# A change to a kernel

A Trainium2 kernel in raw Bass. Each change is traced through the code before it is run; then its result is given, and at the end why.

## The kernel

This version passes the check below. Lines that stand in the diff are not repeated here, as marked.

~~~python
from contextlib import ExitStack
import numpy as np
import concourse.bass as bass
from concourse import mybir
F32 = mybir.dt.float32
F32R = mybir.dt.float32r
I32 = mybir.dt.int32
ALU = mybir.AluOpType
ACT = mybir.ActivationFunctionType
P = 128
D = 128
TABLES = 26
F = TABLES + 1
# ... lines 14 to 26 stand in the diff
FEATS = 2
FPAD = 32
BATCH = 8
BATCHES = 4
WIDTH = 3
RECTS = [(3, 5), (6, 8), (9, 11), (12, 14), (15, 18), (18, 20), (21, 24), (24, 26), (1, 2)]
RECT_AT = [sum(x[1] for x in RECTS[:n]) for n in range(len(RECTS))]
ZP_CHUNKS = 4
# ... lines 35 to 51 stand in the diff
        def sb(name, shape, dt=F32):
            return ctx.enter_context(nc.sbuf_tensor(name, shape, dt))
        def lo(name, shape):
            at = (nc.sbuf_base + 31) // 32 * 32
            part = ctx.enter_context(nc.sbuf_tensor(name, shape, F32R, align_bytes=32))
            return part, nc.alloc_sbuf_tensor_at(f"{name}_before", shape, F32, offset=at)
        def pb(name, shape):
            return ctx.enter_context(nc.psum_tensor(name, shape, F32))
# ... lines 60 to 68 stand in the diff
        hot = sb("hot", [P, HOTS, UNIT, HALF], F32R)
        dense = sb("dense", [P, HALF])
# ... lines 71 to 87 stand in the diff
        ps_gram = [pb(f"ps_gram{i}", [P, BATCH, P]) for i in range(2)]
        ps_mlp = [pb(f"ps_mlp{i}", [P, 512]) for i in range(2)]
        constants_set = sem("constants_set")
        ident_ready = sem("ident_ready")
        row_no_ready = sem("row_no_ready")
# ... lines 93 to 99 stand in the diff
        rows_landed = [sem(f"rows_landed{n}") for n in range(TURNS)]
        ids_row_landed = [sem(f"ids_row_landed{i}") for i in range(IDS)]
        dense_landed, dense_put = sem("dense_landed"), sem("dense_put")
        hot_built, hot_free = sem("hot_built"), sem("hot_free")
        turned, emptied = sem("turned"), sem("emptied")
        unstaged = sem("unstaged")
        gram_done = sem("gram_done")
# ... lines 107 to 114 stand in the diff
        def feature(t, first, stop):
            return feat[t % FEATS][:].rearrange("d (c j f) -> d f j c", j=4, f=FPAD)[:, first:stop, :, :]
        def by_group(x):
            return x.rearrange("d f (j c) -> d f j c", j=4)
        @block.sync
        def _(sp):
# ... lines 121 to 133 stand in the diff
                sp.dma_start(dense[:], dense_t[:, h * HALF:(h + 1) * HALF]).then_inc(dense_landed, 16)
            def pack(t):
                h = t // 2
                if t % 2 == 0:
                    if h >= 2:
                        sp.wait_ge(mlp_done, OUTS * (h - 2) + HID1 // P)
                    sp.dma_start(zp[h % 2][:, ZP_CHUNKS - 1, :], dense_t[:, h * HALF:(h + 1) * HALF]
                                 ).then_inc(packed_dense[h % 2], 16)
                sp.wait_ge(z_by_act, BATCHES * (t + 1))
                sp.wait_ge(z_by_dve, BATCHES * (t + 1))
                q = 32 * (t % 4)
                for (g, height), at in zip(RECTS, RECT_AT):
# ... lines 146 to 176 stand in the diff
            pool.wait_ge(ids_landed, 16)
            for t in range(TILES):
                for n, group in enumerate(GROUPS):
                    if t >= 1:
                        pool.wait_ge(turned, TURNS * (t - 1) + n + 1)
                    for f in group:
                        nc.gpsimd.indirect_dma_start(
                            rows[:, f, :], None, gathered[f],
                            bass.IndirectOffsetOnAxis(ap=ids_now[:, t, f:f + 1], axis=0),
                        ).then_inc(rows_landed[n], 16)
        @block.tensor
        def _(pe):
            def bank_free(at):
                if at >= 2:
                    pe.wait_ge(emptied, at - 1)
            def turn(t, n):
                if t >= TILES:
                    return
                at = FEAT_AT["tile", t, n]
                pe.wait_ge(rows_landed[n], 16 * len(GROUPS[n]) * (t + 1))
                bank_free(at)
                for k, f in enumerate(GROUPS[n]):
                    mm = nc.tensor.transpose(ps_feat[at % 2][:, k * P:(k + 1) * P], rows[:, f, :], ident[:])
                mm.then_inc(turned, 1)
            def look_up(h, p):
                if h >= HALVES:
                    return
                at = FEAT_AT["pair", h, p]
                bank_free(at)
                for k in range(2):
# ... lines 207 to 229 stand in the diff
                    if t < FEATS:
                        pe.wait_ge(pads_ready, FEATS)
                at = BATCHES * t + b
                if at >= 2:
                    pe.wait_ge(z_by_act, at - 1)
                    pe.wait_ge(z_by_dve, at - 1)
                for c in range(BATCH):
                    four = x[:, P * (BATCH * b + c):P * (BATCH * b + c + 1)]
# ... lines 238 to 265 stand in the diff
                if h == 0:
                    pe.wait_ge(biases_landed, 16 * 3)
                at = OUTS * h + OUTS - 1
                pe.wait_ge(mlp_copied, at)
                for c in range(HID2 // P):
                    mm = nc.tensor.matmul(ps_mlp[at % 2][0:1, 0:HALF], w3_sb[:, c:c + 1], hid2[:, c, :],
                                          start=(c == 0), stop=(c == HID2 // P - 1))
                mm.then_inc(mlp_done, 1)
            def even(t):
# ... lines 275 to 304 stand in the diff
            products(TILES - 1, 0)
            layer2(late, 0)
            products(TILES - 1, 1)
# ... lines 308 to 325 stand in the diff
            at = BATCHES * t + b
            eng.wait_ge(gram_done, at + 1)
            if t >= 4 and b == 0:
                eng.wait_ge(packed[t % 4], PACK * (t // 4))
            q = 32 * (t % 4)
            for j in js:
                op = copy(z[q:q + 32, :, 32 * j + BATCH * b:32 * j + BATCH * (b + 1)],
                          ps_gram[at % 2][32 * j:32 * (j + 1), :, F * j + 1:F * (j + 1)].rearrange("p c g -> p g c"))
            op.then_inc(done, 1)
        @block.scalar
        def _(act):
            copy = nc.scalar.copy
            def empty_turn(t, n):
                if t >= TILES:
                    return
                at = FEAT_AT["tile", t, n]
                act.wait_ge(turned, TURNS * t + n + 1)
                if t >= FEATS and n == 0:
                    act.wait_ge(gram_done, BATCHES * (t - FEATS + 1))
                group = GROUPS[n]
                copy(feature(t, group.start, group.stop),
                     by_group(ps_feat[at % 2][:, 0:P * len(group)].rearrange("d (f s) -> d f s", s=P))
                     ).then_inc(emptied, 1)
            def empty_pair(h, p):
# ... lines 350 to 356 stand in the diff
                copy(feature(2 * h, GATHERED + 2 * p, GATHERED + 2 * p + 2), by_group(two[:, :, 0:P]))
                if p == 0 and h >= 1:
                    act.wait_ge(unstaged, h)
# ... lines 360 to 374 stand in the diff
                at = OUTS * h + n
                if n == 0 and h == 0:
                    act.wait_ge(biases_landed, 16 * 3)
# ... lines 378 to 385 stand in the diff
                at = OUTS * h + HID1 // P + n
                act.wait_ge(mlp_done, at + 1)
                nc.scalar.activation(hid2[:, n, :], ps_mlp[at % 2][:, 0:HALF], ACT.Relu,
                                     bias=b2_sb[:, n:n + 1]).then_inc(mlp_copied, 1)
            def store_y(h):
                if h < 0:
                    return
                at = OUTS * h + OUTS - 1
                act.wait_ge(mlp_done, at + 1)
                if h > 0:
                    act.wait_ge(y_written, 16 * h)
                copy(y[:], ps_mlp[at % 2][0:1, 0:HALF]).then_inc(mlp_copied, 1)
                act.wait_ge(mlp_copied, at + 1)
                act.dma_start(out[h * HALF:(h + 1) * HALF, :].rearrange("b o -> o b"), y[:]).then_inc(y_written, 16)
            def even(t):
# ... lines 401 to 496 stand in the diff
                    return
                dve.wait_ge(dense_landed, 16 * (t // 2 + 1))
                if t >= FEATS:
                    dve.wait_ge(gram_done, BATCHES * (t - FEATS + 1))
                copy(feature(t, TABLES, F)[:, 0, :, :],
                     dense[:, P * (t % 2):P * (t % 2 + 1)].rearrange("d (j c) -> d j c", j=4)).then_inc(dense_put, 1)
            def unstage(t):
                dve.wait_ge(emptied, FEAT_AT["pair", t // 2, PAIRS - 1] + 1)
                if t >= FEATS:
                    dve.wait_ge(gram_done, BATCHES * (t - FEATS + 1))
# ... lines 507 to 579 stand in the diff
    row = np.full((F, F), -1)
    row[i, j] = row[j, i] = np.arange(len(i))
    done = set()
    for (first, height), at in zip(RECTS, RECT_AT):
        for c in range(WIDTH):
            g = first + c
            if g in done:
                continue
            done.add(g)
            n = min(g, height)
            w[at:at + n, c] = w1[row[order[:n], order[g]]]
    w[:, ZP_CHUNKS - 1] = w1[len(i):]
    return w
def kernel(**inputs):
    import concourse.bacc as bacc
# ... lines 595 to 601 stand in the diff
    arrays["in_ids_gathered"] = np.ascontiguousarray(
        x["ids"][:, gathered].reshape(TILES, P, GATHERED).transpose(1, 0, 2).reshape(P, TILES * GATHERED))
    arrays["in_ids_kept"] = np.ascontiguousarray(x["ids"][:, kept].T)
    for f in range(TABLES):
        arrays[f"in_tbl_{f}"] = tables[f]
    arrays["in_w1"] = lay_out_w1(x["W_top1"], order)
    arrays["in_b1"] = np.ascontiguousarray(x["b_top1"].reshape(-1, P).T)
    arrays["in_w2"] = x["W_top2"]
    arrays["in_b2"] = np.ascontiguousarray(x["b_top2"].reshape(-1, P).T)
    arrays["in_w3"] = np.ascontiguousarray(x["W_top3"].reshape(-1, P).T)
    nc = bacc.Bacc("TRN2", target_bir_lowering=False, num_devices=1)
    aps = {k: nc.dram_tensor(k, a.shape, mybir.dt.from_np(a.dtype), kind="ExternalInput").ap()
           for k, a in arrays.items()}
    out = nc.dram_tensor("out_y", (x["ids"].shape[0], 1), F32, kind="ExternalOutput").ap()
    bass_dlrm_tower(nc, aps["in_dense_t"], aps["in_ids_gathered"], aps["in_ids_kept"],
                    [aps[f"in_tbl_{f}"] for f in gathered], [aps[f"in_tbl_{f}"] for f in kept],
                    aps["in_w1"], aps["in_b1"], aps["in_w2"], aps["in_b2"], aps["in_w3"], out)
    r = run_bass_kernel_spmd(nc, [arrays], core_ids=[0])
    return r.results[0]["out_y"]
~~~

## The check

Each version is built for the chip and then run in the instruction-level simulator with its race detector on. The run must end, and the outputs must be finite and agree with the reference within bounds. A version can fail by a data race, a semaphore race, a deadlock, NaN or inf, wrong values, a read of memory that it has not written, or a refusal by the build. The simulator fills memory that was never written with NaN and refuses most reads of bytes that still belong to an earlier tile.

## Change 1, to the kernel above

~~~diff
--- before.py
+++ after.py
@@ -14,13 +14,17 @@
 HID1, HID2 = 512, 256
 HALF = 2 * P
 TILES, HALVES = 16, 8
-KEPT = 8
-CHUNKS, VROWS = 8, 125
-UNIT = 4
-UNITS = CHUNKS // UNIT
-HOTS = 4
+VROWS = 125
+CHUNKS = [8] * 8 + [10] * 2
+KEPT = len(CHUNKS)
+CHUNK_AT = [sum(CHUNKS[:n]) for n in range(KEPT + 1)]
+UNIT = 2
+UNITS = CHUNK_AT[KEPT] // UNIT
+HOTS = 8
 PAIRS = KEPT // 2
 IDS = 3
+SIZES = sorted(set(CHUNKS))
+ROW_NO_AT = {n: sum(SIZES[:i]) for i, n in enumerate(SIZES)}
 GATHERED = TABLES - KEPT
 GROUPS = [range(f, min(f + 4, GATHERED)) for f in range(0, GATHERED, 4)]
 TURNS = len(GROUPS)
@@ -35,17 +39,24 @@
 PACK = 16 * len(RECTS)
 OUTS = 7
 def feat_turns():
-    order = [("pair", 0, 0)]
-    for t in range(TILES):
+    order = [("tile", 0, n) for n in range(TURNS)] + [("pair", 0, 0), ("pair", 0, 1)]
+    for n in range(TURNS):
+        order += [("tile", 1, n)]
+        if n + 2 < PAIRS:
+            order += [("pair", 0, n + 2)]
+    order += [("pair", 1, 0), ("pair", 1, 1)]
+    for t in range(2, TILES):
         h = t // 2
         if t % 2 == 0:
-            order += [("tile", t, 0), ("pair", h, 1), ("tile", t, 1), ("pair", h, 2), ("tile", t, 2),
-                      ("tile", t, 3), ("pair", h, 3), ("tile", t, 4)]
+            order += [("tile", t, 0), ("pair", h, 2), ("tile", t, 1), ("pair", h, 3), ("tile", t, 2),
+                      ("tile", t, 3), ("pair", h, 4)]
         else:
             order += [("tile", t, n) for n in range(TURNS)]
             if h + 1 < HALVES:
-                order.append(("pair", h + 1, 0))
+                order += [("pair", h + 1, 0), ("pair", h + 1, 1)]
     return {x: n for n, x in enumerate(order)}
+def units_before(h, n):
+    return UNITS * h + CHUNK_AT[n] // UNIT
 FEAT_AT = feat_turns()
 def bass_dlrm_tower(nc, dense_t, ids_gathered, ids_kept, gathered, kept, w1, b1, w2, b2, w3, out):
     with ExitStack() as ctx:
@@ -60,9 +71,9 @@
         def sem(name):
             return ctx.enter_context(nc.semaphore(name))
         ident = sb("ident", [P, P])
-        row_int, row_no = sb("row_int", [P, CHUNKS], I32), sb("row_no", [P, CHUNKS])
-        table_hi = sb("table_hi", [VROWS, KEPT, CHUNKS, D], F32R)
-        table_lo, table = lo("table_lo", [VROWS, KEPT, CHUNKS, D])
+        row_int, row_no = sb("row_int", [P, sum(SIZES)], I32), sb("row_no", [P, sum(SIZES)])
+        table_hi = sb("table_hi", [VROWS, CHUNK_AT[KEPT], D], F32R)
+        table_lo, table = lo("table_lo", [VROWS, CHUNK_AT[KEPT], D])
         ids_now = sb("ids_now", [P, TILES, GATHERED], I32)
         rows = sb("rows", [P, GATHERED, D])
         ids_row = sb("ids_row", [P, IDS, 2, HALF], I32)
@@ -71,17 +82,13 @@
         feat = [sb(f"feat{i}", [P, P * FPAD]) for i in range(FEATS)]
         stage = sb("stage", [P, KEPT, P])
         z = sb("z", [P, TABLES, P])
-        zp_hi = sb("zp_hi", [P, ZP_CHUNKS, HALF], F32R)
-        zp_lo, zp = zip(*[lo(f"zp_lo{i}", [P, ZP_CHUNKS, HALF]) for i in range(2)])
-        w1_hi = sb("w1_hi", [P, ZP_CHUNKS, HID1], F32R)
-        w1_lo, w1_sb = lo("w1_lo", [P, ZP_CHUNKS, HID1])
-        w2_hi = sb("w2_hi", [P, HID1 // P, HID2], F32R)
-        w2_lo, w2_sb = lo("w2_lo", [P, HID1 // P, HID2])
+        zp = [sb(f"zp{i}", [P, ZP_CHUNKS, HALF]) for i in range(2)]
+        w1_sb = sb("w1_sb", [P, ZP_CHUNKS, HID1])
+        w2_sb = sb("w2_sb", [P, HID1 // P, HID2])
         w3_sb = sb("w3_sb", [P, HID2 // P])
         b1_sb = sb("b1_sb", [P, HID1 // P])
         b2_sb = sb("b2_sb", [P, HID2 // P])
-        hid1_hi = sb("hid1_hi", [P, HID1 // P, HALF], F32R)
-        hid1_lo, hid1 = lo("hid1_lo", [P, HID1 // P, HALF])
+        hid1 = sb("hid1", [P, HID1 // P, HALF])
         hid2 = sb("hid2", [P, HID2 // P, HALF])
         y = sb("y", [1, HALF])
         ps_feat = [pb(f"ps_feat{i}", [P, 512]) for i in range(2)]
@@ -93,7 +100,6 @@
         pads_ready = sem("pads_ready")
         weights_landed = sem("weights_landed")
         biases_landed = sem("biases_landed")
-        weights_hi, weights_split = sem("weights_hi"), sem("weights_split")
         table_landed = [sem(f"table_landed{n}") for n in range(KEPT)]
         hi_ready, lo_ready = sem("hi_ready"), sem("lo_ready")
         ids_landed = sem("ids_landed")
@@ -107,8 +113,6 @@
         z_by_act, z_by_dve = sem("z_by_act"), sem("z_by_dve")
         packed = [sem(f"packed{i}") for i in range(4)]
         packed_dense = [sem(f"packed_dense{i}") for i in range(2)]
-        zp_hi_ready, zp_lo_ready = sem("zp_hi_ready"), sem("zp_lo_ready")
-        hid1_hi_ready, hid1_lo_ready = sem("hid1_hi_ready"), sem("hid1_lo_ready")
         mlp_done, mlp_copied = sem("mlp_done"), sem("mlp_copied")
         y_written = sem("y_written")
         block = ctx.enter_context(nc.Block())
@@ -121,13 +125,13 @@
             def load_ids_row(h, p):
                 at = PAIRS * h + p
                 if at >= IDS:
-                    sp.wait_ge(hot_built, 2 * UNITS * (at - IDS + 1))
+                    sp.wait_ge(hot_built, units_before((at - IDS) // PAIRS, 2 * ((at - IDS) % PAIRS) + 2))
                 sp.dma_start(ids_row[:, at % IDS, :, :],
                              ids_kept[2 * p:2 * p + 2, h * HALF:(h + 1) * HALF].partition_broadcast(P)
                              ).then_inc(ids_row_landed[at % IDS], 16)
             def load_table(n):
-                sp.dma_start(table[:, n, :, :].rearrange("p c d -> p (c d)"),
-                             kept[n].rearrange("(p c) d -> p (c d)", c=CHUNKS)).then_inc(table_landed[n], 16)
+                sp.dma_start(table[:, CHUNK_AT[n]:CHUNK_AT[n + 1], :].rearrange("p c d -> p (c d)"),
+                             kept[n].rearrange("(p c) d -> p (c d)", c=CHUNKS[n])).then_inc(table_landed[n], 16)
             def load_dense(h):
                 if h > 0:
                     sp.wait_ge(dense_put, 2 * h)
@@ -146,31 +150,33 @@
                     sp.dma_start(zp[h % 2][at:at + height, 0:WIDTH, P * (t % 2):P * (t % 2 + 1)],
                                  z[q:q + height, g - 1:g - 1 + WIDTH, :]).then_inc(packed[t % 4], 16)
             sp.dma_start(ids_now[:].rearrange("p t f -> p (t f)"), ids_gathered).then_inc(ids_landed, 16)
-            load_ids_row(0, 0)
-            for n in range(KEPT):
-                load_table(n)
-                if n < IDS - 1:
-                    load_ids_row(0, n + 1)
+            for p in range(PAIRS):
+                load_ids_row(0, p)
+                load_table(2 * p)
+                load_table(2 * p + 1)
             load_dense(0)
             sp.dma_start(w1_sb[:], w1).then_inc(weights_landed, 16)
             sp.dma_start(w2_sb[:], w2.rearrange("(k p) m -> p k m", p=P)).then_inc(weights_landed, 16)
             sp.dma_start(w3_sb[:], w3).then_inc(biases_landed, 16)
             sp.dma_start(b1_sb[:], b1).then_inc(biases_landed, 16)
             sp.dma_start(b2_sb[:], b2).then_inc(biases_landed, 16)
-            load_ids_row(0, 3)
             for t in range(TILES + 2):
                 h = t // 2
+                if t % 2 == 0 and 0 < h < HALVES:
+                    load_ids_row(h, 4)
                 if t >= 2:
                     pack(t - 2)
                 if t % 2 == 0 and h + 1 < HALVES:
                     load_ids_row(h + 1, 0)
                 if t % 2 == 1 and h + 1 < HALVES:
-                    for p in range(1, PAIRS):
+                    for p in range(1, 4):
                         load_ids_row(h + 1, p)
                     load_dense(h + 1)
         @block.gpsimd
         def _(pool):
-            nc.gpsimd.iota(row_int[:], [[1, CHUNKS]], base=0, channel_multiplier=CHUNKS).then_inc(row_no_ready, 1)
+            for n in SIZES:
+                nc.gpsimd.iota(row_int[:, ROW_NO_AT[n]:ROW_NO_AT[n] + n], [[1, n]], base=0, channel_multiplier=n
+                               ).then_inc(row_no_ready, 1)
             pool.wait_ge(constants_set, 1)
             nc.gpsimd.affine_select(out=ident[:], in_=ident[:], compare_op=ALU.not_equal, fill=1.0, base=0,
                                     pattern=[[-1, P]], channel_multiplier=1).then_inc(ident_ready, 1)
@@ -207,23 +213,23 @@
                     n = 2 * p + k
                     if h == 0:
                         pe.wait_ge(lo_ready, n + 1)
-                    for half in range(UNITS):
-                        u = UNITS * (KEPT * h + n) + half
+                    for i in range(CHUNKS[n] // UNIT):
+                        u = units_before(h, n) + i
                         pe.wait_ge(hot_built, u + 1)
                         for c in range(UNIT):
-                            ch = UNIT * half + c
+                            ch = UNIT * i + c
                             for part in (table_hi, table_lo):
                                 mm = nc.tensor.matmul(ps_feat[at % 2][:, k * HALF:(k + 1) * HALF],
-                                                      part[:, n, ch, :], hot[0:VROWS, u % HOTS, c, :],
+                                                      part[:, CHUNK_AT[n] + ch, :], hot[0:VROWS, u % HOTS, c, :],
                                                       start=(ch == 0 and part is table_hi),
-                                                      stop=(ch == CHUNKS - 1 and part is table_lo))
+                                                      stop=(ch == CHUNKS[n] - 1 and part is table_lo))
                         mm.then_inc(hot_free, 1)
             def products(t, b):
                 if t < 0 or t >= TILES:
                     return
                 x = feat[t % FEATS]
                 if b == 0:
-                    pe.wait_ge(emptied, FEAT_AT["tile", t, TURNS - 1] + 1)
+                    pe.wait_ge(emptied, max(FEAT_AT["tile", t, TURNS - 1], FEAT_AT["pair", t // 2, PAIRS - 1]) + 1)
                     pe.wait_ge(dense_put, t + 1)
                     if t % 2 == 1:
                         pe.wait_ge(unstaged, t // 2 + 1)
@@ -238,28 +244,33 @@
                     mm = nc.tensor.matmul(ps_gram[at % 2][:, c, 0:4 * F], four,
                                           four.rearrange("d (j f) -> d j f", f=FPAD)[:, :, 0:F], start=True, stop=True)
                 mm.then_inc(gram_done, 1)
-            def split_matmuls(at, w_hi, w_lo, x_hi, x_lo, n):
+            def layer1(h, n):
+                if h < 0:
+                    return
+                at = OUTS * h + n
+                if n == 0:
+                    for t in (2 * h, 2 * h + 1):
+                        pe.wait_ge(packed[t % 4], PACK * (t // 4 + 1))
+                    pe.wait_ge(packed_dense[h % 2], 16 * (h // 2 + 1))
+                    if h == 0:
+                        pe.wait_ge(weights_landed, 16 * 2)
                 if at >= 2:
                     pe.wait_ge(mlp_copied, at - 1)
                 for c in range(ZP_CHUNKS):
-                    for k, (w, x) in enumerate([(w_hi, x_hi), (w_hi, x_lo), (w_lo, x_hi)]):
-                        mm = nc.tensor.matmul(ps_mlp[at % 2][:, 0:HALF], w[:, c, n * P:(n + 1) * P], x[:, c, :],
-                                              start=(c == 0 and k == 0), stop=(c == ZP_CHUNKS - 1 and k == 2))
+                    mm = nc.tensor.matmul(ps_mlp[at % 2][:, 0:HALF], w1_sb[:, c, n * P:(n + 1) * P], zp[h % 2][:, c, :],
+                                          start=(c == 0), stop=(c == ZP_CHUNKS - 1))
                 mm.then_inc(mlp_done, 1)
-            def layer1(h, n):
-                if h < 0:
-                    return
-                if n == 0:
-                    pe.wait_ge(zp_lo_ready, h + 1)
-                    if h == 0:
-                        pe.wait_ge(weights_split, 2)
-                split_matmuls(OUTS * h + n, w1_hi, w1_lo, zp_hi, zp_lo[h % 2], n)
             def layer2(h, n):
                 if h < 0:
                     return
-                if n == 0:
-                    pe.wait_ge(hid1_lo_ready, HID1 // P * (h + 1))
-                split_matmuls(OUTS * h + HID1 // P + n, w2_hi, w2_lo, hid1_hi, hid1_lo, n)
+                at = OUTS * h + HID1 // P + n
+                pe.wait_ge(mlp_copied, at - 1)
+                for c in range(HID1 // P):
+                    if n == 0:
+                        pe.wait_ge(mlp_copied, OUTS * h + c + 1)
+                    mm = nc.tensor.matmul(ps_mlp[at % 2][:, 0:HALF], w2_sb[:, c, n * P:(n + 1) * P], hid1[:, c, :],
+                                          start=(c == 0), stop=(c == HID1 // P - 1))
+                mm.then_inc(mlp_done, 1)
             def layer3(h):
                 if h < 0:
                     return
@@ -275,30 +286,40 @@
                 h = t // 2
                 turn(t, 0)
                 products(t - 1, 0)
-                look_up(h, 1)
+                look_up(h, 2)
                 turn(t, 1)
                 products(t - 1, 1)
-                look_up(h, 2)
+                look_up(h, 3)
                 turn(t, 2)
                 layer2(h - 3, 0)
                 products(t - 1, 2)
                 layer2(h - 3, 1)
                 turn(t, 3)
-                look_up(h, 3)
+                look_up(h, 4)
                 products(t - 1, 3)
                 layer3(h - 3)
-                turn(t, 4)
             def odd(t):
                 h = t // 2
                 for b in range(BATCHES):
                     turn(t, b)
                     products(t - 1, b)
                     layer1(h - 2, b)
-                turn(t, 4)
                 look_up(h + 1, 0)
+                look_up(h + 1, 1)
             pe.wait_ge(ident_ready, 1)
+            for n in range(TURNS):
+                turn(0, n)
             look_up(0, 0)
-            for t in range(0, TILES, 2):
+            look_up(0, 1)
+            for n in range(TURNS):
+                turn(1, n)
+                if n + 2 < PAIRS:
+                    look_up(0, n + 2)
+            for b in range(BATCHES):
+                products(0, b)
+            look_up(1, 0)
+            look_up(1, 1)
+            for t in range(2, TILES, 2):
                 even(t)
                 odd(t + 1)
             late = HALVES - 3
@@ -308,18 +329,13 @@
             layer2(late, 1)
             products(TILES - 1, 2)
             layer3(late)
-            layer1(late + 1, 0)
             products(TILES - 1, 3)
-            for n in range(1, HID1 // P):
-                layer1(late + 1, n)
-            layer2(late + 1, 0)
-            layer2(late + 1, 1)
-            layer3(late + 1)
-            for n in range(HID1 // P):
-                layer1(late + 2, n)
-            layer2(late + 2, 0)
-            layer2(late + 2, 1)
-            layer3(late + 2)
+            for h in (late + 1, late + 2):
+                for n in range(HID1 // P):
+                    layer1(h, n)
+                layer2(h, 0)
+                layer2(h, 1)
+                layer3(h)
         def copy_products(eng, copy, js, done, t, b):
             if t < 0 or t >= TILES:
                 return
@@ -350,7 +366,7 @@
                 if h >= HALVES:
                     return
                 at = FEAT_AT["pair", h, p]
-                act.wait_ge(hot_free, UNITS * (KEPT * h + 2 * p + 2))
+                act.wait_ge(hot_free, units_before(h, 2 * p + 2))
                 two = ps_feat[at % 2][:].rearrange("d (f s) -> d f s", s=HALF)
                 if p == 0 and h >= 1:
                     act.wait_ge(gram_done, BATCHES * (2 * h - 1))
@@ -360,15 +376,6 @@
                 copy(stage[:, 2 * p:2 * p + 2, :], two[:, :, P:HALF]).then_inc(emptied, 1)
             def take(t, b):
                 copy_products(act, copy, (2, 3), z_by_act, t, b)
-            def split_zp(h):
-                if h < 0:
-                    return
-                if h >= 1:
-                    act.wait_ge(mlp_done, OUTS * (h - 1) + HID1 // P)
-                for t in (2 * h, 2 * h + 1):
-                    act.wait_ge(packed[t % 4], PACK * (t // 4 + 1))
-                act.wait_ge(packed_dense[h % 2], 16 * (h // 2 + 1))
-                copy(zp_hi[:], zp[h % 2][:]).then_inc(zp_hi_ready, 1)
             def result1(h, n):
                 if h < 0:
                     return
@@ -378,8 +385,6 @@
                 act.wait_ge(mlp_done, at + 1)
                 nc.scalar.activation(hid1[:, n, :], ps_mlp[at % 2][:, 0:HALF], ACT.Relu,
                                      bias=b1_sb[:, n:n + 1]).then_inc(mlp_copied, 1)
-                act.wait_ge(mlp_copied, at + 1)
-                copy(hid1_hi[:, n, :], hid1[:, n, :]).then_inc(hid1_hi_ready, 1)
             def result2(h, n):
                 if h < 0:
                     return
@@ -401,96 +406,84 @@
                 h = t // 2
                 empty_turn(t, 0)
                 take(t - 1, 0)
-                empty_pair(h, 1)
+                empty_pair(h, 2)
                 empty_turn(t, 1)
                 take(t - 1, 1)
-                empty_pair(h, 2)
+                empty_pair(h, 3)
                 empty_turn(t, 2)
                 result2(h - 3, 0)
                 take(t - 1, 2)
                 result2(h - 3, 1)
                 empty_turn(t, 3)
-                split_zp(h - 2)
-                empty_pair(h, 3)
+                empty_pair(h, 4)
                 take(t - 1, 3)
                 store_y(h - 3)
-                empty_turn(t, 4)
             def odd(t):
                 h = t // 2
                 for b in range(BATCHES):
                     empty_turn(t, b)
                     take(t - 1, b)
                     result1(h - 2, b)
-                empty_turn(t, 4)
                 empty_pair(h + 1, 0)
+                empty_pair(h + 1, 1)
             def split_table(n):
                 act.wait_ge(table_landed[n], 16)
-                copy(table_hi[:, n, :, :], table[:, n, :, :]).then_inc(hi_ready, 1)
-            for n in range(2):
+                chunks = slice(CHUNK_AT[n], CHUNK_AT[n + 1])
+                copy(table_hi[:, chunks, :], table[:, chunks, :]).then_inc(hi_ready, 1)
+            for n in range(TURNS):
+                empty_turn(0, n)
                 split_table(n)
             empty_pair(0, 0)
-            for n in range(2, 4):
-                split_table(n)
-            empty_turn(0, 0)
+            split_table(4)
+            split_table(5)
             empty_pair(0, 1)
-            for n in range(4, 6):
-                split_table(n)
-            empty_turn(0, 1)
-            empty_pair(0, 2)
-            for n in range(6, 8):
-                split_table(n)
-            empty_turn(0, 2)
-            empty_turn(0, 3)
-            empty_pair(0, 3)
-            act.wait_ge(weights_landed, 16 * 2)
-            copy(w1_hi[:], w1_sb[:]).then_inc(weights_hi, 1)
-            copy(w2_hi[:], w2_sb[:]).then_inc(weights_hi, 1)
-            empty_turn(0, 4)
-            odd(1)
+            for n in range(TURNS):
+                empty_turn(1, n)
+                if n < 2:
+                    split_table(6 + 2 * n)
+                    split_table(7 + 2 * n)
+                if n + 2 < PAIRS:
+                    empty_pair(0, n + 2)
+            for b in range(BATCHES):
+                take(0, b)
+            empty_pair(1, 0)
+            empty_pair(1, 1)
             for t in range(2, TILES, 2):
                 even(t)
                 odd(t + 1)
             late = HALVES - 3
             take(TILES - 1, 0)
-            split_zp(late + 1)
             result2(late, 0)
             take(TILES - 1, 1)
             result2(late, 1)
             take(TILES - 1, 2)
             store_y(late)
-            result1(late + 1, 0)
             take(TILES - 1, 3)
-            for n in range(1, HID1 // P):
-                result1(late + 1, n)
-            split_zp(late + 2)
-            result2(late + 1, 0)
-            result2(late + 1, 1)
-            store_y(late + 1)
-            for n in range(HID1 // P):
-                result1(late + 2, n)
-            result2(late + 2, 0)
-            result2(late + 2, 1)
-            store_y(late + 2)
+            for h in (late + 1, late + 2):
+                for n in range(HID1 // P):
+                    result1(h, n)
+                result2(h, 0)
+                result2(h, 1)
+                store_y(h)
             act.wait_ge(y_written, 16 * HALVES)
         @block.vector
         def _(dve):
             copy = nc.vector.tensor_copy
-            def rest(lo, x, hi):
-                return nc.vector.tensor_tensor(lo, x, hi.bitcast(F32), ALU.subtract)
             def build(h, p):
                 if h >= HALVES:
                     return
                 at = PAIRS * h + p
                 dve.wait_ge(ids_row_landed[at % IDS], 16 * (at // IDS + 1))
                 for n in (2 * p, 2 * p + 1):
-                    for half in range(UNITS):
-                        u = UNITS * (KEPT * h + n) + half
+                    no = ROW_NO_AT[CHUNKS[n]]
+                    for i in range(CHUNKS[n] // UNIT):
+                        u = units_before(h, n) + i
                         if u >= HOTS:
                             dve.wait_ge(hot_free, u - HOTS + 1)
                         for c in range(UNIT):
-                            ch = UNIT * half + c
                             op = nc.vector.tensor_scalar(hot[0:VROWS, u % HOTS, c, :], ids_row[0:VROWS, at % IDS, n % 2, :],
-                                                         row_no[0:VROWS, ch:ch + 1], None, ALU.is_equal)
+                                                         row_no[0:VROWS, no + UNIT * i + c:no + UNIT * i + c + 1], None,
+                                                         ALU.is_equal)
                         op.then_inc(hot_built, 1)
             def put_dense(t):
                 if t >= TILES:
@@ -507,73 +500,48 @@
                 copy(feature(t, GATHERED, TABLES), by_group(stage[:])).then_inc(unstaged, 1)
             def take(t, b):
                 copy_products(dve, copy, (0, 1), z_by_dve, t, b)
-            def rest_zp(h):
-                if h < 0:
-                    return
-                dve.wait_ge(zp_hi_ready, h + 1)
-                rest(zp_lo[h % 2][:], zp[h % 2][:], zp_hi[:]).then_inc(zp_lo_ready, 1)
-            def rest_hid1(h, n):
-                if h < 0:
-                    return
-                dve.wait_ge(hid1_hi_ready, HID1 // P * h + n + 1)
-                rest(hid1_lo[:, n, :], hid1[:, n, :], hid1_hi[:, n, :]).then_inc(hid1_lo_ready, 1)
             def even(t):
                 h = t // 2
-                rest_hid1(h - 3, 3)
-                build(h, 1)
+                build(h, 2)
                 take(t - 1, 0)
-                build(h, 2)
+                build(h, 3)
                 take(t - 1, 1)
                 put_dense(t)
-                build(h, 3)
+                build(h, 4)
                 take(t - 1, 2)
-                rest_zp(h - 2)
                 take(t - 1, 3)
+                build(h + 1, 0)
             def odd(t):
                 h = t // 2
                 unstage(t)
-                build(h + 1, 0)
                 put_dense(t)
-                take(t - 1, 0)
-                take(t - 1, 1)
-                rest_hid1(h - 2, 0)
-                take(t - 1, 2)
-                rest_hid1(h - 2, 1)
-                take(t - 1, 3)
-                rest_hid1(h - 2, 2)
+                for b in range(BATCHES):
+                    take(t - 1, b)
+                build(h + 1, 1)
             def split_table(n):
                 dve.wait_ge(hi_ready, n + 1)
-                rest(table_lo[:, n, :, :], table[:, n, :, :], table_hi[:, n, :, :]).then_inc(lo_ready, 1)
+                chunks = slice(CHUNK_AT[n], CHUNK_AT[n + 1])
+                nc.vector.tensor_tensor(table_lo[:, chunks, :], table[:, chunks, :], table_hi[:, chunks, :].bitcast(F32),
+                                        ALU.subtract).then_inc(lo_ready, 1)
             nc.vector.memset(ident[:], 0.0).then_inc(constants_set, 1)
             for i in range(FEATS):
                 nc.vector.memset(feat[i][:].rearrange("d (s f) -> d s f", f=FPAD)[:, :, F:FPAD], 0.0
                                  ).then_inc(pads_ready, 1)
-            dve.wait_ge(row_no_ready, 1)
+            dve.wait_ge(row_no_ready, len(SIZES))
             copy(row_no[:], row_int[:]).then_inc(row_no_ready, 1)
-            dve.wait_ge(row_no_ready, 2)
+            dve.wait_ge(row_no_ready, len(SIZES) + 1)
             for p in range(PAIRS):
                 build(0, p)
                 split_table(2 * p)
                 split_table(2 * p + 1)
             put_dense(0)
-            dve.wait_ge(weights_hi, 2)
-            rest(w1_lo[:], w1_sb[:], w1_hi[:]).then_inc(weights_split, 1)
-            rest(w2_lo[:], w2_sb[:], w2_hi[:]).then_inc(weights_split, 1)
+            build(1, 0)
             odd(1)
             for t in range(2, TILES, 2):
                 even(t)
                 odd(t + 1)
-            late = HALVES - 3
-            rest_hid1(late, 3)
-            take(TILES - 1, 0)
-            rest_zp(late + 1)
-            for b in range(1, BATCHES):
+            for b in range(BATCHES):
                 take(TILES - 1, b)
-            for n in range(HID1 // P):
-                rest_hid1(late + 1, n)
-            rest_zp(late + 2)
-            for n in range(HID1 // P):
-                rest_hid1(late + 2, n)
 def lay_out_w1(w1, order):
     w = np.zeros((P, ZP_CHUNKS, w1.shape[1]), w1.dtype)
     i, j = np.triu_indices(F, k=1)
@@ -595,7 +563,7 @@
     from concourse.bass_utils import run_bass_kernel_spmd
     x = {k: np.asarray(v) for k, v in inputs.items()}
     tables = [x[f"tbl_{f}"] for f in range(TABLES)]
-    kept = [f for f in range(TABLES) if len(tables[f]) == CHUNKS * VROWS][:KEPT]
+    kept = sorted(range(TABLES), key=lambda f: len(tables[f]))[:KEPT]
     gathered = [f for f in range(TABLES) if f not in kept]
     order = np.array(gathered + kept + [TABLES])
     arrays = {"in_dense_t": np.ascontiguousarray(x["r_dense_x"].T)}
~~~

### Trace

**Step 1. Hunks in order.**
- Constants: `CHUNKS` becomes a list (8 tables of 8 chunks, 2 of 10). `KEPT` = 10, `UNIT` = 2, `UNITS` = 84/2 = 42, `HOTS` = 8, `PAIRS` = 5, `GATHERED` = 16, `TURNS` = 4.
- `feat_turns` gets a new order for the `ps_feat` turns, and `units_before` is new.
- Buffers: `row_int`, `row_no`, `table_hi`, `table_lo`/`table` are resized. The hi/lo splits of `zp`, `w1`, `w2` and `hid1` go away.
- Semaphores: `weights_hi`, `weights_split`, `zp_*_ready` and `hid1_*_ready` are removed.
- SP: `load_ids_row`, `load_table`, the prologue order and the loop order change.
- Pool: there are two iotas, each incrementing `row_no_ready`.
- PE: `look_up` runs in units of 2 chunks. `products` waits on a max. `layer1`/`layer2` are fp32, and the orders change.
- ACT: the empties are reordered, `split_zp` is gone, and `split_table` copies a slice.
- DVE: `build` uses units of 2 and is reordered. The `rest_*` helpers are gone.
- Host: `kept` is sorted by table length.

**Step 2. Space.** New bytes per partition: ident 512, row_int/row_no 144, tables 2·43008, ids_now 1024, rows 8192, ids_row 6144, hot 16384, dense 1024, feat 32768, stage 5120, z 13312, zp 8192, w1 8192, w2 4096, w3/b1/b2 32, hid1 4096, hid2 2048, y 1024. The sum is 198320, about 60 bytes under the old version's total. The SBUF page of the Trainium skill gives about 208 KiB usable, so it fits. PSUM is 2 + 4 + 2 banks, unchanged.

**Step 3. Row numbers.** `SIZES` = [8, 10] and `ROW_NO_AT` = {8: 0, 10: 8}. The iotas fill columns 0:8 and 8:18. DVE waits for 2, copies, then waits for 3. `row_no[p, no + 2i + c]` equals p·n + ch, which matches the `(p c) d` table layout. The host table lengths are not printed, so whether the two largest kept tables have 1250 rows cannot be checked.

**Step 4. Bank turns.** `FEAT_AT` gives tile 0 = 0..3, pairs (0,0), (0,1) = 4, 5, then tile(1,0) = 6, pair(0,2) = 7, tile(1,1) = 8, pair(0,3) = 9, tile(1,2) = 10, pair(0,4) = 11, tile(1,3) = 12, pair(1,0) = 13, pair(1,1) = 14. The PE prologue and the ACT prologue run in exactly this order. For t = 2 the order is tile, pair 2, tile, pair 3, tile, tile, pair 4, as both `even` bodies have it. `bank_free(at)` therefore waits for the empty two turns back. `products(2,0)` waits for max(20, 21) + 1 = 22, which ACT reaches in `even(2)`.

**Step 5. Id rows.** Could a load overwrite a slot still being read? Load `at` = 3 waits for `hot_built` 8, the end of pair 0. `at` = 4 waits for 16, and `at` = 5 waits for `units_before(0, 6)` = 24. `at` = 8 waits for the end of pair (1,0), 42 + 8 = 50. Each wait covers the last read of the slot, and the SP loads run in ascending `at`. No fault there.

**Step 6. MLP without splits.** The waits of `split_zp` on `packed` and `packed_dense` now stand in `layer1`. `weights_landed` 32 replaces `weights_split`. `layer2(h,0)` waits for `mlp_copied` 7h + c + 1 before reading `hid1[:, c, :]`. The overwrite of `hid1` by `result1(h+1, n)` follows `mlp_done` ≥ 7(h+1) + n + 1, and matmuls complete in program order, as the PSUM page of the Trainium skill states. The rewrite of `zp` by `pack` waits for `mlp_done` at 7(h−2) + 4. These close.

**Step 7. Does the prologue over `hot` make progress?** DVE runs, for p in 0..4: `build(0, p)`, then `split_table(2*p)`, `split_table(2*p + 1)`. In `build`, `if u >= HOTS: dve.wait_ge(hot_free, u - HOTS + 1)`.
- p = 0: units 0..7, no wait. Then lo_ready reaches 2.
- p = 1: units 8..15, the last waiting for hot_free 8. PE `look_up(0,0)` needs lo_ready 1 and 2, which exist. ACT's interleaved splits of tables 0..3 need only tables that SP issued before its `hot_built` waits. Proceeds.
- p = 2: units 16..23, up to hot_free 16, from `look_up(0,1)`, lo_ready 4. Proceeds.
- p = 3: units 24..31, up to hot_free 24, from `look_up(0,2)`, lo_ready 6. Proceeds.

**Step 8. The last pair, p = 4.** Tables 8 and 9 have 10 chunks, five units each, so units 32..41, ten in all for eight slots. Units 32..39 wait for hot_free 25..32. Those are the frees of tables 6 and 7 in `look_up(0,3)`, whose lo_ready 8 is given after `build(0,3)`. Unit 40 waits for hot_free 40 − 8 + 1 = 33, the free of unit 32, the first unit of table 8.

Who gives it? Only PE's `mm.then_inc(hot_free, 1)` in `look_up(0,4)`, n = 8. Before that stands `if h == 0: pe.wait_ge(lo_ready, n + 1)`, that is lo_ready ≥ 9. The ninth increment comes only from DVE's `split_table(8)`, which stands after `build(0, 4)` on the same DVE stream. DVE waits for PE at unit 40 and PE waits for DVE at lo_ready 9. No other line increments `hot_free` or `lo_ready`.

**Step 9. Could anything loosen the cycle?** `hot_free` counts one per unit of 2 chunks and `lo_ready` one per table, so no count runs ahead. DVE's queue is strict FIFO, so the split cannot pass the blocked build. ACT may already have given `hi_ready` 9, but the subtraction is DVE's. For h ≥ 1 there is no lo_ready wait, so ten units through eight slots would be harmless. Only the prologue closes the cycle.

**Step 10. Other places.** In `build(1,0)` unit 42 waits for 35 and unit 49 for 42, all after `look_up(0,4)`, so they would be fine if reached. The order of the even and odd loops on SP and DVE (load `at` = 10 after pack(0), before `build(2,0)`) shows no second cycle.

**Step 11. Weighing.** No race or illegal operand shows in the printed lines before the prologue. The cycle of step 8 depends on no timing and is met on every schedule, before the first products. The forecast is a deadlock, with DVE held at `hot_free` ≥ 33 and PE at `lo_ready` ≥ 9.

Verdict before the run: it deadlocks (chance of passing: 3 in 100).

### Result

The version deadlocked.

~~~text
DeadlockException: Deadlock detected!
simulate(): machine quiescent with 23 timeline(s) still parked — deadlock:
  core 0 I-1405: parked on SemWait { wait: SyncWait { sync_type: semaphore, id: 117, ant_name: Some("lo_ready"), wait_mode: sem_ge_imm, wait_value: Some(9), wait_reg: None }, receive_overhead_ns: 12 }
  core 0 I-4350: parked on SemWait { wait: SyncWait { sync_type: semaphore, id: 129, ant_name: Some("hot_free"), wait_mode: sem_ge_imm, wait_value: Some(42), wait_reg: None }, receive_overhead_ns: 8 }
  core 0 I-501: parked on SemWait { wait: SyncWait { sync_type: semaphore, id: 130, ant_name: Some("turned"), wait_mode: sem_ge_imm, wait_value: Some(8), wait_reg: None }, receive_overhead_ns: 8 }
  core 0 I-5082: parked on SemWait { wait: SyncWait { sync_type: semaphore, id: 129, ant_name: Some("hot_free"), wait_mode: sem_ge_imm, wait_value: Some(33), wait_reg: None }, receive_overhead_ns: 7 }
[cut]
~~~

## Trying a fix

Step 8 found it: I-1405 is PE at `lo_ready` 9, I-5082 DVE at `hot_free` 33 for unit 40. ACT's 42 and Pool's `turned` 8 follow; the rest is cut. `split_table(8)` must precede `build(0, 4)`; reordering keeps `HOTS` and its space.

~~~diff
--- before.py
+++ after.py
@@ -532,7 +532,7 @@
             dve.wait_ge(row_no_ready, len(SIZES) + 1)
             for p in range(PAIRS):
-                build(0, p)
                 split_table(2 * p)
                 split_table(2 * p + 1)
+                build(0, p)
             put_dense(0)
             build(1, 0)
~~~

Before `build(0, 4)`, `lo_ready` is 10, so PE can free unit 32. DVE now waits for `hi_ready` earlier: ACT's splits 8 and 9 need `empty_pair(0, 2)`, hence only builds 0 to 2, and SP's tables 8 and 9 need only `hot_built` 16. No new cycle appears, and space is unchanged. The remaining risk is a hidden fault in later loops, or the unprinted table lengths; both look small. Chance of passing: 90 in 100.

The patched version passed the check.

The run confirms that ten units pass through eight slots once both splits come first; the patched version was not run on a chip. The patch cures the fault and keeps `HOTS = 8`. It gives up building before the splits for pairs 0 to 3 too, where eight units fitted; by the code, moving only `split_table(8)` before `build(0, 4)` would do, since units 40 and 41 wait only for frees of table 8. No second place needs mending.

## Why change 1 failed

The rule comes from the code: while `lo_ready` follows the build on DVE, one pair's units must fit in `HOTS`. Before the change `HOTS` was 4 and a pair took four units, so it always fitted. A chip would hang too (not run), since the waits cannot be satisfied and the Trainium skill's page on debugging hangs lists unsatisfiable semaphore waits as a cause.

The trace in hindsight. The forecast was right, and step 8 decided it.

Step 2 is false in "about 60 bytes under the old version's total": the old total adds up to 198368 bytes, so 198320 is 48 bytes under it. The conclusion that it fits stands.

Step 3 left the host table lengths open because they are not printed; the pass of the patched version, which has the same host code, settles that doubt for this input. It also bears out step 9's remark that ten units through eight slots is harmless for later halves, since `HOTS` stayed at 8 and all halves ran. No second fault showed.

To carry over. When a change alters how many ring slots one build step fills, compare that count with the ring size wherever the consumer also waits for something the producer issues only after the build, and do so for the largest step, here the 10-chunk pair.
